# A change to a kernel

A Trainium2 kernel in raw Bass. Each change is traced through the code before it is run; then its result is given, and at the end why.

## The reference

~~~python
import numpy as np
import jax
import jax.numpy as jnp
def _softmax(x, axis=-1):
    return jax.nn.softmax(x, axis=axis)
def _gelu(x):
    return jax.nn.gelu(x, approximate=True)
def _silu(x):
    return jax.nn.silu(x)
def _sigmoid(x):
    return jax.nn.sigmoid(x)
def _layernorm(x, axis=-1, eps=1e-5):
    m = jnp.mean(x, axis=axis, keepdims=True)
    v = jnp.var(x, axis=axis, keepdims=True)
    return (x - m) / jnp.sqrt(v + eps)
def _scatter_add(tgt, idx, src, axis=0):
    return tgt.at[idx].add(src)
def _segment_sum(src, seg, n):
    return jax.ops.segment_sum(src, seg, n)
kernel_name = 'mk_rec_standalone_d1_rec_724ae1'
def setup_inputs(seed: int = 0):
    np.random.seed(seed)
    _w = jnp.asarray
    def _rec_inputs():
        import jax
        import jax.numpy as jnp
        _rk = jax.random.key(seed)
        r_feature_emb = 7.22013e-05 + 1.00017 * jax.random.normal(jax.random.fold_in(_rk, 1), (4096, 32, 64), jnp.float32)
        return r_feature_emb
    r_feature_emb = _rec_inputs()
    def _L0_rec_setup():
        import jax, jax.numpy as jnp
        import numpy as np
        from itertools import combinations
        NUM_FIELDS = 32
        EMBED = 64
        PAIRS = np.array(list(combinations(range(NUM_FIELDS), 2)), dtype=np.int32)
        key = jax.random.key(seed)
        k1, k2 = jax.random.split(key)
        feature_emb = jax.random.normal(k1, (4096, NUM_FIELDS, EMBED), dtype=jnp.float32)
        W = jax.random.normal(k2, (PAIRS.shape[0], EMBED, EMBED), dtype=jnp.float32) * (1.0 / np.sqrt(EMBED))
        return {'feature_emb': feature_emb, 'W': W}
    _L0_rec_all = _L0_rec_setup()
    _L0_rec_in = {k: v for k, v in _L0_rec_all.items() if k in ('W', )}
    del _L0_rec_all
    return {
        "r_feature_emb": r_feature_emb,
        "L0_rec_W": _L0_rec_in["W"],
    }
def reference(r_feature_emb, L0_rec_W):
    import jax
    import jax.numpy as jnp
    def _L0_rec_ref(feature_emb, W):
        import jax, jax.numpy as jnp
        import numpy as np
        from itertools import combinations
        NUM_FIELDS = 32
        EMBED = 64
        PAIRS = np.array(list(combinations(range(NUM_FIELDS), 2)), dtype=np.int32)
        idx_i = jnp.asarray(PAIRS[:, 0])
        idx_j = jnp.asarray(PAIRS[:, 1])
        v_i = feature_emb[:, idx_i, :]
        v_j = feature_emb[:, idx_j, :]
        proj = jnp.einsum('bpe,pfe->bpf', v_i, W)
        return proj * v_j
    y = _L0_rec_ref(r_feature_emb, L0_rec_W)
    return y
_drawn_inputs = setup_inputs
def setup_inputs(seed=0):
    import zlib
    import numpy as np
    out = dict(_drawn_inputs(seed))
    spreads = {}
    factors = {}
    for name, (base, spread) in spreads.items():
        noise = np.random.default_rng([zlib.crc32(name.encode()), seed]).standard_normal(out[name].shape)
        drawn = base * np.exp(spread * noise) if base else spread * noise
        out[name] = jnp.asarray(drawn.astype(out[name].dtype))
    for name, factor in factors.items():
        out[name] = (out[name] * factor).astype(out[name].dtype)
    return out
~~~

## The kernel

This version passes the check below.

~~~python
from contextlib import ExitStack
import concourse.bass as bass
from concourse import mybir
F32 = mybir.dt.float32
MULT = mybir.AluOpType.mult
NOT_EQUAL = mybir.AluOpType.not_equal
COPY = mybir.ActivationFunctionType.Copy
P = 128
BATCH, FIELDS, EMBED = 4096, 32, 64
TILES = BATCH // P
PAIRS = FIELDS * (FIELDS - 1) // 2
COLS = PAIRS * EMBED
BANK = 512
GROUPS = FIELDS // 2
GROUP_PAIRS = [FIELDS - 1 - 2 * g for g in range(GROUPS)]
GROUP_START = [sum(GROUP_PAIRS[:g]) * EMBED for g in range(GROUPS)]
W_COLS = sum(GROUP_PAIRS) * EMBED
SLOT_COLS = 2 * BANK
def pairs_of(i):
    return FIELDS - 1 - i
def first_pair(i):
    return i * (FIELDS - 1) - i * (i - 1) // 2
def plan_steps():
    def wide(groups):
        for g in groups:
            cut = 16 if pairs_of(2 * g + 1) >= 24 else 8
            yield [[(i, i + 1, cut)] for i in (2 * g, 2 * g + 1)]
            yield [[(i, i + 1 + cut, pairs_of(i) - cut)] for i in (2 * g, 2 * g + 1)]
    def whole(*sides):
        return [[(i, i + 1, pairs_of(i)) for i in side] for side in sides]
    return [*wide(range(0, 4)), whole((20,), (21,)), whole((22,), (23,)), *wide(range(4, 8)),
            whole((16,), (17,)), whole((18,), (19,)), whole((24, 26, 28, 30), (25, 27, 29))]
STEPS = plan_steps()
N = len(STEPS)
UNITS = 2 * N
FIRST_STEP_OF_GROUP = [min(s for s in range(N) for side in STEPS[s] for p in side if p[0] // 2 == g)
                       for g in range(GROUPS)]
TURN_SECOND_BEFORE = 6
TURN_NEXT_BEFORE = 18
FIRST_STEP_OF_SECOND = min(FIRST_STEP_OF_GROUP[GROUPS // 2:])
LAST_STEP_OF_FIRST = max(s for s in range(N) for side in STEPS[s] for p in side if p[0] // 2 < GROUPS // 2)
assert TURN_SECOND_BEFORE < FIRST_STEP_OF_SECOND and LAST_STEP_OF_FIRST < TURN_NEXT_BEFORE
SLOTS = 4
RING_A_TILE = UNITS + 2
assert RING_A_TILE % SLOTS == 0
STORE_FIELDS = [range(0, 4), range(4, 8), range(20, 24), range(8, 12), range(12, 16), range(16, 20), range(24, 31)]
STORE_PLACE = [0, 1, 2, 3, 4, 5, 2]
STORES = len(STORE_FIELDS)
STORE_START = [first_pair(f[0]) * EMBED for f in STORE_FIELDS]
STORE_COLS = [sum(pairs_of(i) for i in f) * EMBED for f in STORE_FIELDS]
STORE_OF_FIELD = {i: k for k, f in enumerate(STORE_FIELDS) for i in f}
PLACES = max(STORE_PLACE) + 1
PLACE_COLS = [max(n for n, q in zip(STORE_COLS, STORE_PLACE) if q == place) for place in range(PLACES)]
PLACE_START = [sum(PLACE_COLS[:place]) for place in range(PLACES)]
STORES_AT = [STORE_PLACE.count(place) for place in range(PLACES)]
def unit_of_store(k):
    return max(2 * s + h for s in range(N) for h in range(2) for p in STEPS[s][h]
               if STORE_OF_FIELD[p[0]] == k)
LAST_UNIT_OF_STORE = [unit_of_store(k) for k in range(STORES)]
def pieces(side):
    out, col = [], 0
    for i, j, pairs in side:
        wcol = GROUP_START[i // 2] + (j - i - 1) * EMBED
        end = col + pairs * EMBED
        while col < end:
            n = min(end, (col // BANK + 1) * BANK) - col
            out.append((i, col, wcol, n))
            col, wcol = col + n, wcol + n
    return out
def build(nc, x, wt, out):
    with ExitStack() as ctx:
        def sbuf(name, shape):
            return ctx.enter_context(nc.sbuf_tensor(name, shape, F32))
        def sem(name):
            return ctx.enter_context(nc.semaphore(name))
        w = sbuf("w", [P, W_COLS])
        x_rows = sbuf("x_rows", [P, 2, FIELDS * EMBED])
        x_turned = sbuf("x_turned", [P, GROUPS, P])
        stage = sbuf("stage", [P, sum(PLACE_COLS)])
        identity = sbuf("identity", [P, P])
        slots = [ctx.enter_context(nc.psum_tensor(f"slot{s}", [P, SLOT_COLS], F32)) for s in range(4)]
        x_landed = [sem(f"x_landed{b}") for b in range(2)]
        w_landed = [sem(f"w_landed{g}") for g in range(GROUPS)]
        identity_zeroed = sem("identity_zeroed")
        identity_ready = sem("identity_ready")
        half_turned = sem("half_turned")
        x_turned_ready = sem("x_turned_ready")
        even_multiplied = sem("even_multiplied")
        odd_multiplied = sem("odd_multiplied")
        unit_done = sem("unit_done")
        stored = [sem(f"stored{place}") for place in range(PLACES)]
        block = ctx.enter_context(nc.Block())
        def over_tiles(tile):
            for t in range(TILES):
                tile(t, t % 2, t == 0, t == TILES - 1)
        def place_of(u):
            return u + (u // 2 >= TURN_SECOND_BEFORE) + (u // 2 >= TURN_NEXT_BEFORE)
        def slot_at(place):
            return slots[place % SLOTS]
        SECOND_PLACE = 2 * TURN_SECOND_BEFORE
        NEXT_PLACE = 2 * TURN_NEXT_BEFORE + 1
        FIRST_TURN_SLOT = slots[SLOTS - 1]
        def stage_of(k):
            a = PLACE_START[STORE_PLACE[k]]
            return stage[:, a:a + STORE_COLS[k]]
        def stores_before(t, k):
            place = STORE_PLACE[k]
            return t * (16 * STORES_AT[place]) + 16 * STORE_PLACE[:k].count(place)
        def x_landings(t, buffer):
            return (t - buffer) * 8 + 16
        @block.sync
        def _(sp):
            def tile(t, buffer, first, last):
                for k in range(STORES):
                    sp.wait_ge(unit_done, t * UNITS + LAST_UNIT_OF_STORE[k] + 1)
                    a, n = STORE_START[k], STORE_COLS[k]
                    sp.dma_start(out[bass.ds(t * P, P), a:a + n], stage_of(k)).then_inc(stored[STORE_PLACE[k]], 16)
            for g in sorted(range(GROUPS), key=lambda g: FIRST_STEP_OF_GROUP[g]):
                a, n = GROUP_START[g], GROUP_PAIRS[g] * EMBED
                sp.dma_start(w[:, a:a + n], wt[:, a:a + n]).then_inc(w_landed[g], 16)
            over_tiles(tile)
            for place in range(PLACES):
                sp.wait_ge(stored[place], 16 * STORES_AT[place] * TILES)
        @block.gpsimd
        def _(pool):
            nc.gpsimd.memset(identity[:, :], 0.0).then_inc(identity_zeroed, 1)
            pool.wait_ge(identity_zeroed, 1)
            nc.gpsimd.affine_select(out=identity[:, :], in_=identity[:, :], compare_op=NOT_EQUAL, fill=1.0,
                                    base=0, pattern=[[-1, P]], channel_multiplier=1).then_inc(identity_ready, 1)
        @block.scalar
        def _(act):
            def load_x(t, buffer):
                act.dma_start(x_rows[:, buffer, :], x[bass.ds(t * P, P), :]).then_inc(x_landed[buffer], 16)
            def evacuate_turned(count, half, slot):
                act.wait_ge(half_turned, count)
                a = half * GROUPS // 2
                nc.scalar.activation(x_turned[:, a:a + GROUPS // 2, :],
                                     slot[:, :].rearrange("p (g b) -> p g b", b=P), COPY).then_inc(x_turned_ready, 1)
            def tile(t, buffer, first, last):
                if not last:
                    if not first:
                        act.wait_ge(unit_done, t * UNITS)
                    load_x(t + 1, 1 - buffer)
                evacuate_turned(2 * t + 2, 1, slot_at(SECOND_PLACE))
                if not last:
                    evacuate_turned(2 * t + 3, 0, slot_at(NEXT_PLACE))
            load_x(0, 0)
            evacuate_turned(1, 0, FIRST_TURN_SLOT)
            over_tiles(tile)
        @block.tensor
        def _(pe):
            def turn(buffer, half, slot):
                for n in range(GROUPS // 2):
                    g = half * GROUPS // 2 + n
                    last = nc.tensor.transpose(slot[:, n * P:(n + 1) * P],
                                               x_rows[:, buffer, g * P:(g + 1) * P], identity[:, :])
                last.then_inc(half_turned, 1)
            def wait_for_slot(t, place, first, last):
                before = place - SLOTS
                if before == NEXT_PLACE and last:
                    before -= SLOTS
                if before == SECOND_PLACE:
                    pe.wait_ge(x_turned_ready, 2 * t + 2)
                elif before == NEXT_PLACE:
                    pe.wait_ge(x_turned_ready, 2 * t + 3)
                elif before >= 0:
                    pe.wait_ge(unit_done, t * UNITS + before - (before > SECOND_PLACE) - (before > NEXT_PLACE) + 1)
                elif not first:
                    pe.wait_ge(unit_done, (t - 1) * UNITS + UNITS + before + 1)
            def multiply(t, buffer, p, first, last):
                even, odd = (pieces(side) for side in STEPS[p])
                even_place, odd_place = place_of(2 * p), place_of(2 * p + 1)
                even_slot, odd_slot = slot_at(even_place), slot_at(odd_place)
                if p == 0:
                    pe.wait_ge(x_turned_ready, 2 * t + 1)
                if p == FIRST_STEP_OF_SECOND:
                    pe.wait_ge(x_turned_ready, 2 * t + 2)
                if first:
                    for g in range(GROUPS):
                        if FIRST_STEP_OF_GROUP[g] == p:
                            pe.wait_ge(w_landed[g], 16)
                for n in range(max(len(even), len(odd))):
                    if n == 0:
                        wait_for_slot(t, even_place, first, last)
                    if n < len(even):
                        i, col, wcol, cols = even[n]
                        done = nc.tensor.matmul(even_slot[:, col:col + cols], x_turned[0:EMBED, i // 2, :],
                                                w[0:EMBED, wcol:wcol + cols], start=True, stop=True)
                        if n == len(even) - 1:
                            done.then_inc(even_multiplied, 1)
                    if n == 0:
                        wait_for_slot(t, odd_place, first, last)
                    if n < len(odd):
                        i, col, wcol, cols = odd[n]
                        done = nc.tensor.matmul(odd_slot[:, col:col + cols], x_turned[EMBED:P, i // 2, :],
                                                w[EMBED:P, wcol:wcol + cols], start=True, stop=True)
                        if n == len(odd) - 1:
                            done.then_inc(odd_multiplied, 1)
            def tile(t, buffer, first, last):
                for p in range(N):
                    if p == TURN_SECOND_BEFORE:
                        wait_for_slot(t, SECOND_PLACE, first, last)
                        turn(buffer, 1, slot_at(SECOND_PLACE))
                    if p == TURN_NEXT_BEFORE and not last:
                        pe.wait_ge(x_landed[1 - buffer], x_landings(t + 1, 1 - buffer))
                        wait_for_slot(t, NEXT_PLACE, first, last)
                        turn(1 - buffer, 0, slot_at(NEXT_PLACE))
                    multiply(t, buffer, p, first, last)
            pe.wait_ge(identity_ready, 1)
            pe.wait_ge(x_landed[0], x_landings(0, 0))
            turn(0, 0, FIRST_TURN_SLOT)
            over_tiles(tile)
        @block.vector
        def _(dve):
            def tile(t, buffer, first, last):
                dve.wait_ge(x_landed[buffer], x_landings(t, buffer))
                opened = set()
                for p in range(N):
                    for half in range(2):
                        multiplied = (even_multiplied, odd_multiplied)[half]
                        dve.wait_ge(multiplied, t * N + p + 1)
                        slot, col = slot_at(place_of(2 * p + half)), 0
                        for i, j, pairs in STEPS[p][half]:
                            k, n = STORE_OF_FIELD[i], pairs * EMBED
                            if k not in opened:
                                opened.add(k)
                                if not first or STORE_PLACE[k] in STORE_PLACE[:k]:
                                    dve.wait_ge(stored[STORE_PLACE[k]], stores_before(t, k))
                            a = (first_pair(i) + j - i - 1) * EMBED - STORE_START[k]
                            done = nc.vector.tensor_tensor(stage_of(k)[:, a:a + n], slot[:, col:col + n],
                                                           x_rows[:, buffer, j * EMBED:j * EMBED + n], MULT)
                            col += n
                        done.then_inc(unit_done, 1)
            over_tiles(tile)
def kernel(r_feature_emb, L0_rec_W):
    import numpy as np
    import concourse.bacc as bacc
    from concourse.bass_utils import run_bass_kernel_spmd
    x = np.ascontiguousarray(r_feature_emb).reshape(BATCH, FIELDS * EMBED)
    wp = np.asarray(L0_rec_W).transpose(2, 0, 1)
    wt = np.zeros((P, W_COLS), np.float32)
    for i in range(FIELDS - 1):
        a, half, n = GROUP_START[i // 2], i % 2 * EMBED, pairs_of(i)
        wt[half:half + EMBED, a:a + n * EMBED] = wp[:, first_pair(i):first_pair(i) + n, :].reshape(EMBED, n * EMBED)
    nc = bacc.Bacc("TRN2", target_bir_lowering=False, num_devices=1)
    x_dram = nc.dram_tensor("x", x.shape, F32, kind="ExternalInput").ap()
    wt_dram = nc.dram_tensor("wt", wt.shape, F32, kind="ExternalInput").ap()
    out_dram = nc.dram_tensor("out", (BATCH, COLS), F32, kind="ExternalOutput").ap()
    build(nc, x_dram, wt_dram, out_dram)
    result = run_bass_kernel_spmd(nc, [{"x": x, "wt": wt}], core_ids=[0])
    return result.results[0]["out"].reshape(BATCH, PAIRS, EMBED)
~~~

## The check

Each version is built for the chip and then run in the instruction-level simulator with its race detector on. The run must end, and the outputs must be finite and agree with the reference within bounds. A version can fail by a data race, a semaphore race, a deadlock, NaN or inf, wrong values, a read of memory that it has not written, or a refusal by the build. The simulator fills memory that was never written with NaN and refuses most reads of bytes that still belong to an earlier tile.

## Change 1, to the kernel above

~~~diff
--- before.py
+++ after.py
@@ -67,6 +67,10 @@
             out.append((i, col, wcol, n))
             col, wcol = col + n, wcol + n
     return out
+def rows_by_seven(rows):
+    for b in range(4):
+        for n in range(0, rows // 4, 7):
+            yield b + 4 * n, min(b + 4 * (n + 7), rows)
 def build(nc, x, wt, out):
     with ExitStack() as ctx:
         def sbuf(name, shape):
@@ -78,9 +82,16 @@
         x_turned = sbuf("x_turned", [P, GROUPS, P])
         stage = sbuf("stage", [P, sum(PLACE_COLS)])
         identity = sbuf("identity", [P, P])
+        unused = sbuf("unused", [8, 1])
         slots = [ctx.enter_context(nc.psum_tensor(f"slot{s}", [P, SLOT_COLS], F32)) for s in range(4)]
         x_landed = [sem(f"x_landed{b}") for b in range(2)]
         w_landed = [sem(f"w_landed{g}") for g in range(GROUPS)]
+        SLICED = range(6, 10)
+        SLICED_COLS = slice(GROUP_START[SLICED[0]], GROUP_START[SLICED[-1] + 1])
+        LOWER_SLICES = list(rows_by_seven(P // 2))
+        lower_landed = sem("lower_landed")
+        upper_landed = sem("upper_landed")
+        unused_landed = sem("unused_landed")
         identity_zeroed = sem("identity_zeroed")
         identity_ready = sem("identity_ready")
         half_turned = sem("half_turned")
@@ -116,6 +127,12 @@
                     a, n = STORE_START[k], STORE_COLS[k]
                     sp.dma_start(out[bass.ds(t * P, P), a:a + n], stage_of(k)).then_inc(stored[STORE_PLACE[k]], 16)
             for g in sorted(range(GROUPS), key=lambda g: FIRST_STEP_OF_GROUP[g]):
+                if g == SLICED[0]:
+                    for first_row, end_row in LOWER_SLICES:
+                        sp.dma_start(w[first_row:end_row:4, SLICED_COLS],
+                                     wt[first_row:end_row:4, SLICED_COLS]).then_inc(lower_landed, 16)
+                if g in SLICED:
+                    continue
                 a, n = GROUP_START[g], GROUP_PAIRS[g] * EMBED
                 sp.dma_start(w[:, a:a + n], wt[:, a:a + n]).then_inc(w_landed[g], 16)
             over_tiles(tile)
@@ -127,6 +144,11 @@
             pool.wait_ge(identity_zeroed, 1)
             nc.gpsimd.affine_select(out=identity[:, :], in_=identity[:, :], compare_op=NOT_EQUAL, fill=1.0,
                                     base=0, pattern=[[-1, P]], channel_multiplier=1).then_inc(identity_ready, 1)
+            for first_row in (64, 65, 66, 67, 96, 97, 98, 99):
+                pool.dma_start(unused[:, :], wt[0:8, 0:1]).then_inc(unused_landed, 16)
+                rows = slice(first_row, first_row + 32, 4)
+                pool.dma_start(w[rows, SLICED_COLS], wt[rows, SLICED_COLS]).then_inc(upper_landed, 16)
+            pool.wait_ge(unused_landed, 16 * 8)
         @block.scalar
         def _(act):
             def load_x(t, buffer):
@@ -177,7 +199,10 @@
                     pe.wait_ge(x_turned_ready, 2 * t + 2)
                 if first:
                     for g in range(GROUPS):
-                        if FIRST_STEP_OF_GROUP[g] == p:
+                        if FIRST_STEP_OF_GROUP[g] == p and g in SLICED:
+                            pe.wait_ge(lower_landed, 16 * len(LOWER_SLICES))
+                            pe.wait_ge(upper_landed, 16 * 8)
+                        elif FIRST_STEP_OF_GROUP[g] == p:
                             pe.wait_ge(w_landed[g], 16)
                 for n in range(max(len(even), len(odd))):
                     if n == 0:
~~~

### Trace

1. Hunks in order.
   - Hunk 1 adds `rows_by_seven`, which yields start and end row pairs.
   - Hunk 2 adds the SBUF tensor `unused` `[8, 1]`, the constants `SLICED`, `SLICED_COLS` and `LOWER_SLICES`, and the semaphores `lower_landed`, `upper_landed` and `unused_landed`.
   - Hunk 3 changes the sync queue. For groups 6 to 9 the per-group load of `w` is replaced by row-strided loads of the lower 64 rows.
   - Hunk 4 adds sixteen DMAs to the gpsimd queue, eight into `unused` and eight into the upper rows of `w`, and then a wait.
   - Hunk 5 changes the tensor engine's waits for groups 6 to 9.

2. `rows_by_seven(64)`: `rows // 4` is 16, so `n` takes 0, 7, 14.
   - For b = 0 the pairs are (0, 28), (28, 56), (56, 64). With step 4 these are rows 0..24 (seven), 28..52 (seven) and 56, 60 (two).
   - For b = 1 they are (1, 29), (29, 57), (57, 64), ending in rows 57, 61.
   - For b = 3 they are (3, 31), (31, 59), (59, 64), giving 3..27, 31..55 and 59, 63.
   - Each residue covers 16 rows, so rows 0..63 are covered exactly once by 12 slices. No two lower DMAs share a row.

3. Columns: `GROUP_PAIRS` is 31, 29, ..., 1, and groups 6 to 9 hold 19 + 17 + 15 + 13 = 64 pairs, or 4096 contiguous columns. `SLICED_COLS` ends at `GROUP_START[10]`, which exists. The other groups' `w` loads stay outside this range, so no group loses its writer and none is written twice.

4. Emission order on sync: first steps are groups 0 to 3 at 0, 2, 4, 6; groups 10, 11 at 8, 9; groups 4 to 7 at 10, 12, 14, 16; groups 8, 9 at 18, 19; groups 12 to 15 at 20. Group 6 comes before 7, 8 and 9. At `if g == SLICED[0]:` the 12 loads go out once, and the `continue` skips the whole-group load for 6 to 9. Nothing on this queue waits in between, so no cycle arises.

5. Upper rows: starts 64..67 with end start + 32 give 8 rows each: 64, 68, ..., 92 up to 67, ..., 95. Starts 96..99 give 96, ..., 124 up to 99, ..., 127. Together these are rows 64..127, each once. Are the ends legal? `slice(97, 129, 4)`, `slice(98, 130, 4)` and `slice(99, 131, 4)` pass 128. Under NumPy-like slicing they clip to 128, and the last selected row is 127 at most. No selected byte is out of bounds; whether the builder rejects such an end is not shown by these lines.

6. Is a partition step of 4 legal? The one-row step rule in the Trainium skill's SBUF page concerns compute engines. These are DMAs, and the stride is in dim 0, from which its DMA page says the partition is taken. The last dim is 4096 contiguous fp32 values, 16 KiB a row. No cast, transpose or accumulate is involved. This closes.

7. Do the tensor engine's waits cover the data? At step 14 it meets `pe.wait_ge(lower_landed, 16 * len(LOWER_SLICES))`, which is 192 from 12 DMAs of 16, and `pe.wait_ge(upper_landed, 16 * 8)`, which is 128 from 8 DMAs. Both thresholds are the total of all increments to the semaphore, so partial counts from several DMAs in flight cannot meet them early. Steps 16, 18 and 19 repeat satisfied waits. Even rows 0..63 and odd rows 64..127 have both landed before the matmuls read `w[0:EMBED, ...]` or `w[EMBED:P, ...]`. Later tiles follow in program order and `w` is never rewritten.

8. Could the gpsimd additions delay anything into a deadlock? `identity_ready` is incremented by `affine_select`, issued before the DMAs, so the first transposes do not depend on them. The only new wait on that queue, `pool.wait_ge(unused_landed, 16 * 8)`, stands after all sixteen DMAs and 8 × 16 = 128 increments meet it. No deadlock.

9. Space, in bytes per partition: `w` 256 × 64 × 4 = 65536; `x_rows` 16384; `x_turned` 8192; `identity` 512; `stage` (118 + 102 + 38 + 86 + 70 + 54) × 256 = 119808. The sum is 210432. Against about 208 KiB this leaves about 2,400. `unused` needs 4 bytes plus padding, so it fits. PSUM is untouched.

10. Now the writes to `unused`. The loop runs
   `pool.dma_start(unused[:, :], wt[0:8, 0:1]).then_inc(unused_landed, 16)`
   eight times. Every trip writes the same eight 4-byte cells, on partitions 0..7 of `unused`. Trip 0 is followed by the load of rows 64..92, then trip 1 writes `unused` again. Does anything order trip 1's write after trip 0's? Between them there is only another `dma_start`; the single wait on `unused_landed` comes after trip 7. No other engine waits on that semaphore.

11. Could the common queue supply the order? The Trainium skill's DMA page states that two DMAs through one engine are not ordered in their writes, that nothing orders DMAs across the 16 engines, and that the completion semaphore is the ordering a kernel author has. Its round-robin cursor suggests an intent: the small DMA uses eight engines and moves the cursor so each real upper load starts at the same place. That places transfers on engines; it does not order completion. Eight write-after-write pairs to the same bytes are therefore unordered.

12. Does it matter that the values agree and nobody reads `unused`? The outputs do not depend on it. A race detector, however, judges accesses and ordering edges, and two unordered writes to one address are a data race whatever the values. The source `wt[0:8, 0:1]` is read-only DRAM, so only the destination conflicts. If the detector credits a single queue with in-order writes, the pair would go unreported; the printed lines do not settle that.

13. Weighing: the loads of `w` cover every row and column once and are fully awaited, so wrong values, unwritten reads and hangs are not supported. The slice ends beyond 128 are a lesser build risk. The repeated unguarded writes to `unused` are met at gpsimd's second dummy DMA, on every schedule. The forecast is a data race between the dummy DMAs into `unused`, with a pass possible if the detector treats one queue as ordered.

Verdict before the run: it fails with a data race (chance of passing: 33 in 100).

### Result

The version was refused by the build.

~~~text
ValueError: Your last dimension for wt ap.ap=[[16384, 8]] isn't contiguous! This results in O(n) DMAs for 1 element each. Fix or silence with `dma_start(..., allow_slow_non_contiguous=True)` or `with nc.allow_non_contiguous_dma(reason=...)`, which add [1, 1] padding
  line 274, in kernel: build(nc, x_dram, wt_dram, out_dram)
  line 141, in build: @block.gpsimd
  line 148, in _: pool.dma_start(unused[:, :], wt[0:8, 0:1]).then_inc(unused_landed, 16)
~~~

## Trying a fix

The build refuses the source of `pool.dma_start(unused[:, :], wt[0:8, 0:1])`, a line that the change added. `wt` has `W_COLS` = 256 * 64 = 16384 columns. The slice `0:1` leaves one element in each of eight rows, so the pattern is `[[16384, 8]]`: the only dimension left steps a whole row. A repair needs a unit-step last dimension with more than one element, and still eight rows, so that the small DMA keeps its engine count. Two columns give `[[16384, 8], [1, 2]]`. The destination must widen as well, and separate columns per trip also remove the eight unordered writes to the same cells found in step 10. The other new DMAs end in the 4096 contiguous columns of `SLICED_COLS`, so they do not share the slip.

~~~diff
--- before.py
+++ after.py
@@ -83,5 +83,5 @@
         stage = sbuf("stage", [P, sum(PLACE_COLS)])
         identity = sbuf("identity", [P, P])
-        unused = sbuf("unused", [8, 1])
+        unused = sbuf("unused", [8, 16])
         slots = [ctx.enter_context(nc.psum_tensor(f"slot{s}", [P, SLOT_COLS], F32)) for s in range(4)]
         x_landed = [sem(f"x_landed{b}") for b in range(2)]
@@ -145,6 +145,6 @@
             nc.gpsimd.affine_select(out=identity[:, :], in_=identity[:, :], compare_op=NOT_EQUAL, fill=1.0,
                                     base=0, pattern=[[-1, P]], channel_multiplier=1).then_inc(identity_ready, 1)
-            for first_row in (64, 65, 66, 67, 96, 97, 98, 99):
-                pool.dma_start(unused[:, :], wt[0:8, 0:1]).then_inc(unused_landed, 16)
+            for n, first_row in enumerate((64, 65, 66, 67, 96, 97, 98, 99)):
+                pool.dma_start(unused[:, 2 * n:2 * n + 2], wt[0:8, 0:2]).then_inc(unused_landed, 16)
                 rows = slice(first_row, first_row + 32, 4)
                 pool.dma_start(w[rows, SLICED_COLS], wt[rows, SLICED_COLS]).then_inc(upper_landed, 16)
~~~

Each small DMA now moves runs of two adjacent elements, and the eight trips fill columns 0 to 15 of `unused` without overlap. The semaphore totals stay at 128, and `unused` takes 64 bytes per partition of the about 2,400 left. The hidden risk is in the next line: for `first_row` 97, 98 and 99 the slice ends at 129, 130 and 131, past the 128 rows, which the builder may refuse instead of clipping. A pass is more likely. Chance of passing: 76 in 100.

The patched version was refused by the build.

~~~text
IndexError: slice (Some(97), Some(129), Some(4)) for dimension 0 is out of range [0, 128] for [128, 16384]
  line 274, in kernel: build(nc, x_dram, wt_dram, out_dram)
  line 141, in build: @block.gpsimd
  line 150, in _: pool.dma_start(w[rows, SLICED_COLS], wt[rows, SLICED_COLS]).then_inc(upper_landed, 16)
~~~

### A second try, on top of the first

The first try's cause was right and its fault is gone: the small DMA on line 149 is accepted, and a second fault that it hid now shows in the load after it. The message names start 97, end 129 and step 4 against a range that ends at 128. They come from `rows = slice(first_row, first_row + 32, 4)`, which the change added, at `first_row` 97; 64 to 67 give ends of at most 99, and 96 gives exactly 128. Starts 98 and 99 would give 130 and 131. Step 5 left open whether the builder clips; it does not. Eight rows at step 4 end at `first_row` + 28, so the exclusive end can be `first_row` + 29. From 99 that is 128, and every start still selects eight rows. The slices of `rows_by_seven` are bounded by `min(..., rows)`.

~~~diff
--- before.py
+++ after.py
@@ -147,5 +147,5 @@
             for n, first_row in enumerate((64, 65, 66, 67, 96, 97, 98, 99)):
                 pool.dma_start(unused[:, 2 * n:2 * n + 2], wt[0:8, 0:2]).then_inc(unused_landed, 16)
-                rows = slice(first_row, first_row + 32, 4)
+                rows = slice(first_row, first_row + 29, 4)
                 pool.dma_start(w[rows, SLICED_COLS], wt[rows, SLICED_COLS]).then_inc(upper_landed, 16)
             pool.wait_ge(unused_landed, 16 * 8)
~~~

The ends become 93 to 96 and 125 to 128, all within range, and the selected rows 64 to 127 are still each loaded once. Uneven ends such as `(57, 64)` with step 4 already passed the builder on the sync queue, which is built first. Counts stay at 192 and 128, and no destination bytes are shared by two DMAs. What remains is the first simulated run of the sliced loads, in which no unordered access is visible. Chance of passing: 90 in 100.

The patched version passed the check.

The run confirms the widened source and the in-range slice ends together; the patched version was not run on a chip. The patch cures both faults and gives up no part of the change, adding no wait. No run tested the separate columns of `unused` alone, so the race that step 10 suspected is neither shown nor refuted. The second try's "the small DMA on line 149" is off by one: that DMA is on line 148. The first try's "A repair needs a unit-step last dimension" is too strong: the message also offers the flag `allow_slow_non_contiguous=True`.

## Why change 1 failed

Two build rules decide the case, and both come from the messages. In raw Bass a strided last dimension of a DMA is refused unless a flag allows it, and a slice end past its dimension is refused, not clipped. The Trainium skill's DMA page adds that a strided last dim lowers to one descriptor per element. Before the change no DMA took a single column, and the loads of `w` took all rows.

On a chip. The build refuses this version, so no program exists and nothing reaches a chip.

The trace in hindsight. Step 6 stopped short. What it says of the strided loads of `w` holds, and the patched version keeps their partition step of 4. But it asked about legality only for those loads, noting "The last dim is 4096 contiguous fp32 values", and did not put the small DMA to the same test. Steps 10 and 12 quoted `wt[0:8, 0:1]` and asked only about conflicting accesses, not about the shape of the pattern.

Step 5 found the second fault's numbers and rightly left the builder's answer open, though its "Under NumPy-like slicing they clip to 128" leaned the wrong way. Step 13 then called the ends "a lesser build risk" and ranked a race first, though a build refusal is met before any run. The race on `unused` was not run: the version whose small DMAs share cells stopped in the build, and both patched versions use disjoint columns.

Step 11's "Eight write-after-write pairs" is a miscount: eight writes to the same bytes make seven consecutive pairs. The space sum, row cover and semaphore totals stand on recount.

To carry over. When a change adds a DMA, even a small dummy one, write out both access patterns as [step, count] and check that the last dimension is contiguous: a one-column slice of a wide DRAM tensor leaves the row step as the last dimension, which this builder refuses in raw Bass unless the kernel explicitly allows it. Compute every slice's end too, since one past the dimension is refused, not clipped.
